# A change to a kernel

A Trainium2 kernel in Tile. Each change is traced through the code before it is run; then its result is given, and at the end why.

## The inputs

From the reference program:

~~~python
kernel_name = 'mk_conv_attn_hybrid_d2_conv_nchw384_2a8d00'
~~~

The reference program's inputs, by name, type and shape:

~~~text
x: float32 [8, 384, 32, 32]
L0_conv_qkv_w: float32 [384, 1152]
L0_conv_qkv_b: float32 [1152]
L0_conv_proj_w: float32 [384, 384]
L0_conv_proj_b: float32 [384]
L0_conv_mlp_w1: float32 [2, 192]
L0_conv_mlp_b1: float32 [192]
L0_conv_mlp_w2: float32 [192, 8]
L0_conv_mlp_b2: float32 [8]
L1_attn_qkv_w: float32 [1152, 384]
L1_attn_proj_w: float32 [384, 384]
L1_attn_proj_b: float32 [384]
L1_ffn_W1: float32 [1536, 384]
L1_ffn_b1: float32 [1536]
L1_ffn_W2: float32 [384, 1536]
L1_ffn_b2: float32 [384]
~~~

## The kernel

This version passes the check below. Parts that the changes do not touch are left out, as marked.

~~~python
from contextlib import ExitStack
import concourse.bass as bass
import concourse.tile as tile
from concourse import bass_isa, mybir
from concourse._compat import with_exitstack
from concourse.bass import ts
from concourse.masks import make_identity
F32 = mybir.dt.float32
F32R = mybir.dt.float32r
AF = mybir.ActivationFunctionType
ALU = mybir.AluOpType
AX = mybir.AxisListType
PSUM = bass.MemoryType.PSUM
DRAM = bass.MemoryType.DRAM
P = 128
QP = P // 2
B, C, IH, IW = 8, 384, 32, 32
N = IH * IW
KC = C // P
MT = N // P
HALF = 512
NH = N // HALF
# ... lines 23 to 28 left out
HC = HID // 2
# ... lines 30 to 33 left out
GROUPS = 32
H1, D1 = 6, 64
NP1 = H1 // 2
FF = 4 * C
FC = FF // P
# ... lines 39 to 43 left out
CUT = 4096.0
MASK = -4096
INT = mybir.dt.int32
class _Later:
    def __init__(self):
        self.due = []
    def after(self, steps, work):
        self.due.append([steps, work])
# ... lines 52 to 61 left out
def _pipeline(units, first, second):
    held = []
    for u in units:
        held.append((u, first(u)))
        if len(held) > LAG:
            second(*held.pop(0))
    for h in held:
        second(*h)
BLOCKS = [(pair, s) for pair in range(KC) for s in range(2)]
def _masked(nc, out, of):
# ... lines 72 to 86 stand in the diff
        size = 3 * KC * P
        self.slots = [
            t[:, at : at + size] for t in tiles for at in range(0, t.shape[1] - size + 1, size)
        ]
    def load(self, n):
        pair, s = BLOCKS[n]
        self.nc.sync.dma_start(
            self.slots[n % len(self.slots)].bitcast(F32),
            self.there[s * KC + pair].rearrange("p i k c -> p (i k c)"),
        )
    def products(self, n, i, out, part):
        w = self.slots[n % len(self.slots)].rearrange("p (i k c) -> p i k c", i=3, k=KC)
        for k in range(KC):
            for h in range(NH):
                self.nc.tensor.matmul(
                    out[:, h], w[:, i, k], part[k][:, ts(h, HALF)],
                    start=(k == 0 and i != 1), stop=(k == KC - 1 and i != 0),
                )
class _Shared:
    def __init__(self, tc, ctx):
        nc = tc.nc
        self.pool = ctx.enter_context(tc.tile_pool(name="s_pool", bufs=1))
        self.ps = ctx.enter_context(tc.tile_pool(name="s_ps", bufs=4, space=PSUM))
# ... lines 110 to 113 left out
    def mm2(self, name):
        return self.ps.tile([P, NH, HALF], F32, tag="p", name=name)
    def image(self, name):
        return self.pool.tile([P, KC, N], F32, tag="x", name=name)
    def weights(self, name):
        return self.pool.tile([P, KC * 3 * C], F32, tag="w", name=name)
class _Weights:
    def __init__(self, tc, ins, ready, there, shared):
        self.nc, self.ins, self.ready, self.shared = tc.nc, ins, ready, shared
        self.there = there
# ... lines 124 to 129 left out
    def add(self):
# ... lines 131 to 134 left out
        for at in range(0, 3 * C, 2 * HALF):
# ... lines 136 to 145 left out
        for at, n, pm in self.sums:
# ... lines 147 to 149 left out
    def heads(self, k):
# ... lines 151 to 153 left out
        nc.vector.tensor_reduce(hm, w, AX.X, ALU.add)
        nc.gpsimd.tensor_scalar(hm, hm, 1.0 / D1, 1.0, ALU.mult, ALU.mult)
        nc.gpsimd.tensor_sub(w, w, hm.unsqueeze(2).to_broadcast([P, 2 * H1, D1]))
    def store(self):
        self.nc.sync.dma_start(self.ready, self.w.rearrange("p k c -> p (k c)"))
# ... lines 159 to 166 stand in the diff
    def load_weights(self):
        w = self.shared.weights("wqkv")
        self.nc.sync.dma_start(w, self.ready)
        self.wqkv = w.rearrange("p (k c) -> p k c", k=KC)
    def load_image(self):
        self.image = self.shared.image("bx0")
        self.nc.sync.dma_start(self.image, self.x1[0].rearrange("(k p) n -> p k n", p=P))
def _layer0(tc, ins, x1, sums, shared, weights, beside):
# ... lines 175 to 178 left out
    with ExitStack() as ctx:
        const = ctx.enter_context(tc.tile_pool(name="a_const", bufs=1))
        qkp = ctx.enter_context(tc.tile_pool(name="a_qk", bufs=NP0))
        ep = ctx.enter_context(tc.tile_pool(name="a_e", bufs=9))
        small = ctx.enter_context(tc.tile_pool(name="a_small", bufs=2))
        dram = keep.enter_context(tc.tile_pool(name="a_dram", bufs=2, space=DRAM))
        mm2 = shared.mm2
        rsqrt = shared.rsqrt
        def etile(name, shape=(P, N), dtype=F32):
            return ep.tile(list(shape), dtype, tag="e", name=name)
        def flat2(t):
            return t.rearrange("p h q -> p (h q)")
        later = _Later()
# ... lines 192 to 194 left out
        v = const.tile([P, MT, H0, S0], F32, tag="v", name="v")
# ... lines 196 to 199 left out
        QT, QN = 32, 2 * HALF
        rel = etile("rel")
        w1 = const.tile([P, HID], F32, tag="w1", name="w1")
        b1 = const.tile([HC, 2], F32, tag="b1", name="b1")
        w2 = const.tile([HC, 2, QT], F32, tag="w2", name="w2")
        b2 = const.tile([P, 1], F32, tag="b2", name="b2")
        nc.vector.memset(rel, 0.0)
        nc.vector.memset(w2, 0.0)
# ... lines 208 to 213 left out
        with nc.allow_non_contiguous_dma(reason="a bias, once"):
            nc.scalar.dma_start(b1, ins["L0_conv_mlp_b1"].rearrange("(k p) -> p k", p=HC))
            nc.scalar.dma_start(
                w2[:, :, 0:H0], ins["L0_conv_mlp_w2"].rearrange("(k p) h -> p k h", p=HC)
# ... lines 218 to 229 left out
        plain = shared.weights("w0")[:, 0 : KC * 2 * C]
        wqk = plain.rearrange("p (k s h d) -> p k s h d", k=KC, s=2, d=S0)
# ... lines 232 to 317 left out
        def table_part(r, hids):
            pb = mm2(f"pb{r}")
            for k in range(2):
                for g in range(P // QT):
                    nc.tensor.matmul(
                        pb[ts(g, QT), 0], w2[:, k, :], hids[k, g // 2][:, g % 2],
                        start=(k == 0), stop=(k == 1),
                    )
            part = etile(f"part{r}", (P, HALF))
            nc.vector.tensor_scalar_add(backwards(part[:, HALF - 1 : HALF], HALF), pb[:, 0], b2)
            for g in range(P // QT):
                at = g * QN + r * HALF
                n = min(HALF, NREL - at)
                nc.sync.dma_start(
                    table[:, NREL - at - n : NREL - at],
                    part[g * QT : g * QT + H0, HALF - n : HALF],
                )
        def grow_load(h, c, staged):
            run = (WR - 1) * RW + IW
            wide = oT[:, staged, 0 : WR * RW] if staged else etile(f"wide{h}_{c}", (P, WR * RW))
# ... lines 338 to 344 left out
        def grow_turn(h, c, wide):
            last = (WR - 1) * RW + IW - 1
            turned = backwards(wide[:, last : last + 1], (RW, WR), IW)
            if c % 2 == 0:
                nc.scalar.copy(grow[:, h, ts(c, WR), :], turned)
            else:
                nc.vector.tensor_copy(grow[:, h, ts(c, WR), :], turned)
        def group_norm(b, xn):
            stats = small.tile([P, KC, NH, 6], F32, tag="gst", name=f"gst{b}")
            there = dram.tile([C, NH * 6], F32, tag="there", name=f"there{b}")
# ... lines 355 to 357 left out
            of = small.tile([GROUPS, C // GROUPS, 2], F32, tag="gof", name=f"gof{b}")
# ... lines 359 to 362 left out
            def gather():
                with nc.allow_non_contiguous_dma(reason="statistics"):
                    nc.sync.dma_start(
                        there.rearrange("(k p) s -> p k s", p=P),
                        stats.rearrange("p k h s -> p k (h s)"),
                    )
                    nc.sync.dma_start(
                        gs.rearrange("g n s -> g (n s)"),
                        there.rearrange("(g r) s -> g (r s)", g=GROUPS),
                    )
            def scatter():
                nc.vector.bn_aggr(mv, gs)
                nc.gpsimd.tensor_scalar(mv[:, 1:2], mv[:, 1:2], 1e-5, 0.0, ALU.add, ALU.add)
                nc.gpsimd.tensor_tensor(mv[:, 1:2], mv[:, 1:2], rsqrt[:GROUPS], ALU.pow)
                nc.gpsimd.tensor_scalar(
                    mv[:, 0:1], mv[:, 0:1], mv[:, 1:2], -1.0, ALU.mult, ALU.mult
                )
                nc.gpsimd.tensor_copy(of, mv.unsqueeze(1).to_broadcast([GROUPS, C // GROUPS, 2]))
                with nc.allow_non_contiguous_dma(reason="statistics"):
                    nc.sync.dma_start(
                        back.rearrange("(g r) s -> g (r s)", g=GROUPS),
                        of.rearrange("g r s -> g (r s)"),
                    )
                    nc.sync.dma_start(sc, back.rearrange("(k p) s -> p k s", p=P))
            def apply(engine=nc.gpsimd):
                for k in range(KC):
                    engine.tensor_scalar(
                        xn[:, k, :], xn[:, k, :], sc[:, k, 1:2], sc[:, k, 0:1], ALU.mult, ALU.add
# ... lines 391 to 394 left out
        def project_qk(b, xn):
# ... lines 396 to 398 left out
            for pair in range(NF0):
                t = qk[pair]
                for s in range(2):
# ... lines 402 to 413 left out
                    if s == 0:
                        nc.vector.tensor_scalar(
                            t[:, s], flat2(pq), bias, D0**-0.5, ALU.add, ALU.mult
                        )
                    else:
                        nc.scalar.activation(t[:, s], flat2(pq), AF.Identity, bias=bias)
                    later.step()
                for j in range(2):
                    nc.sync.dma_start(
                        qk[NF0][j * S0 + pair * FR : j * S0 + (pair + 1) * FR],
                        t[j * S0 + D0 : (j + 1) * S0],
                    )
# ... lines 426 to 433 stand in the diff
                self.qk = {}
            def tile(self, pair):
                if pair not in self.qk:
                    self.qk[pair] = qkp.tile([P, 2, N], F32, tag="qk", name=f"qk{self.b}_{pair}")
                return self.qk[pair]
            def high(self, k):
                return self.tile(k // 2)[:, k % 2]
            def mask(self, k):
                _masked(nc, self.high(k), self.xn[:, k])
            def highs(self):
                self.parts = [[], [], []]
                for k in range(KC):
                    t = etile(f"xh{self.b}_{k}", dtype=F32R)
                    nc.scalar.copy(t, self.high(k))
                    self.parts[0].append(t)
            def low(self, k):
                t = etile(f"xl{self.b}_{k}", dtype=F32R)
                nc.vector.tensor_sub(t, self.xn[:, k], self.high(k))
                self.parts[1].append(t)
            def mixed(self, k):
                t = etile(f"xd{self.b}_{k}", dtype=F32R)
                _mixed(nc, t, self.parts[1][k].bitcast(F32), self.high(k))
                self.parts[2].append(t)
            def project(self, cuts, n, order):
# ... lines 458 to 460 left out
                ps = mm2("pg" + name), mm2("pm" + name)
                for i in order:
                    cuts.products(n, i, ps[i // 2], self.parts[i])
                by = D0**-0.5 if s == 0 else 1.0
                nc.scalar.activation(
                    t, flat2(ps[1]), AF.Identity, scale=-by / CUT,
                    bias=bq[:, pair : pair + 1] if s == 0 else bqk[:, s, pair : pair + 1],
                )
                nc.vector.scalar_tensor_tensor(
                    t, flat2(ps[0]), by * (1.0 + 1.0 / CUT), t, ALU.mult, ALU.add
# ... lines 471 to 478 left out
        def project_v(b, xn, some=range(MT // 2)):
# ... lines 480 to 495 left out
        def scores(b, qk, u, weigh):
# ... lines 497 to 509 left out
            for j in range(2):
                e = etile(f"e{b}_{pair}_{h}_{m2}_{j}")
# ... lines 512 to 518 left out
            if finish is not None:
                finish()
            return es
        def weigh(b, u, es):
# ... lines 523 to 526 left out
            for i in range(2):
                for r in range(2):
                    keys = ts(r, QP)
                    for j in range(2):
                        nc.tensor.matmul(
                            po[ts(j, S0), r], v[keys, 2 * m2 + i, 2 * pair + j, :],
                            es[j][keys, ts(i, HALF)], start=(m2 == 0 and i == 0),
                            stop=(m2 == MT // 2 - 1 and i == 1),
                        )
            if m2 < MT // 2 - 1:
                return None
            o = oT[:, pair, ts(h, HALF)]
            nc.scalar.copy(o, po[:, 0])
# ... lines 540 to 544 left out
        def divide(b, pair):
# ... lines 546 to 557 left out
            def spread():
# ... lines 559 to 561 left out
                later.after(2, multiply)
            def multiply():
# ... lines 564 to 568 left out
                elif pair == NF0:
# ... lines 570 to 575 left out
            later.after(2 if pair == NF0 else 3, spread)
# ... lines 577 to 593 left out
        def project_out(b, res, pairs):
            for m in range(KC):
                products(b, m, pairs)
                nc.vector.scalar_tensor_tensor(
                    res[m], flat2(pps[b, m]), bp[:, m : m + 1], res[m], ALU.add, ALU.add
                )
                nc.sync.dma_start(x1[b][ts(m, P), :], res[m])
        units = [
            (pair, h, m2) for pair in range(NP0) for h in range(NH) for m2 in range(MT // 2)
        ]
        stages = group_norm(0, first)
        for stage in stages[:3]:
            stage()
        place_weights_qk()
        hids = [hidden(r) for r in range(2)]
        stages[3]()
        load_bias_qk()
        stages[4](nc.vector)
        load_weights_v_out()
        table_part(0, hids[0])
        later.after(1, lambda: table_part(1, hids[1]))
        nc.scalar.activation(tiny[:, 1:2], tiny[:, 0:1], AF.Exp)
        weights.load(*early)
        for at, work in (
            (2, weights.add), (4, weights.means), (5, weights.take), *(
                (at + k, lambda k=k, work=work: work(k))
                for at, work in ((5, weights.subtract), (7, weights.heads)) for k in range(KC)
            ), (10, weights.store),
        ):
            later.after(at, work)
        parts = [(h, c) for h in range(H0) for c in range(4)]
        waiting = []
        def grow_loads(n, staged=None):
            for _ in range(n):
                part = parts.pop(0)
                waiting.append((*part, grow_load(*part, staged)))
# ... lines 630 to 632 left out
        for i, n in enumerate((3, 3, 3, 3, 2, 2, 2, 2)):
            later.after(i + 3 + (i > 3), lambda n=n: grow_turns(n))
            later.after(i + 2, lambda n=n: grow_loads(n))
        for i in range(len(parts) - 20):
            later.after(i + 13, lambda: grow_turns(1))
            later.after(i + 10, lambda i=i: grow_loads(1, 1 + i % NF0))
        qk = project_qk(0, first)
# ... lines 640 to 649 stand in the diff
                done = held.pop(0) if len(held) == LAG else None
                held.append(
                    (u, scores(b, qk, u, lambda: weigh(b, *done) if done else None))
                )
                if i == (8 if b == 0 else 1) and b + 1 < B:
                    xn = load(b + 1)
                    for at, stage in zip((5, 6, 7, 10, 13), group_norm(b + 1, xn)):
                        later.after(at, stage)
                if i == 3 and b > 0:
                    project_out(b - 1, residuals(b - 1, etile), range(NF0))
                if b == B - 1:
                    for at, work in beside:
# ... lines 662 to 678 stand in the diff
                    ahead.mask(i - 26)
            def weigh_held():
                finish = weigh(b, *held.pop(0))
                if finish is not None:
                    finish()
# ... lines 684 to 694 left out
            for k in range(2):
                ahead.low(k)
            project_v(b + 1, xn, [0])
            weigh_held()
            ahead.low(2)
            weigh_held()
            ahead.mixed(0)
            project_v(b + 1, xn, [1])
            for k in range(1, KC):
                ahead.mixed(k)
# ... lines 705 to 718 left out
def _range_check(tc, sums, flag, temp):
# ... lines 720 to 727 left out
    def worst():
        nc.vector.tensor_scalar(good[0], good[0], -1.0, 1.0, ALU.mult, ALU.add)
# ... lines 730 to 738 left out
def _layer0_shifted(tc, ins, x1):
    nc = tc.nc
    x = ins["x"]
    with ExitStack() as ctx:
        const = ctx.enter_context(tc.tile_pool(name="g_const", bufs=1))
# ... lines 744 to 781 left out
        small = ctx.enter_context(tc.tile_pool(name="g_small", bufs=4))
# ... lines 783 to 861 left out
        def batch(b, xt):
# ... lines 863 to 867 left out
            def scores(u):
# ... lines 869 to 884 left out
                nc.vector.tensor_tensor_reduce(
                    out=e, in0=s, in1=grow[:, h, w0 : w0 + IH, :].rearrange("p w c -> p (w c)"),
                    scale=1.0, scalar=-3.4e38, op0=ALU.add, op1=ALU.max, accum_out=mx,
# ... lines 888 to 922 left out
            units = [
# ... lines 924 to 940 left out
def _relative_bias(tc, ins, grow):
    nc = tc.nc
    with ExitStack() as ctx:
        once = ctx.enter_context(tc.tile_pool(name="r_once", bufs=1))
        pool = ctx.enter_context(tc.tile_pool(name="r_pool", bufs=2))
        psum = ctx.enter_context(tc.tile_pool(name="r_psum", bufs=2, space=PSUM))
        dram = ctx.enter_context(tc.tile_pool(name="r_dram", bufs=1, space=DRAM))
# ... lines 948 to 950 left out
        w2 = once.tile([HC, 2, H0], F32, tag="w2", name="w2")
# ... lines 952 to 956 left out
        nc.sync.dma_start(w2, ins["L0_conv_mlp_w2"].rearrange("(k p) h -> p k h", p=HC))
        nc.sync.dma_start(b2, ins["L0_conv_mlp_b2"].unsqueeze(1))
        table = once.tile([H0, NREL], F32, tag="table", name="table")
        for at in range(0, NREL, HALF):
# ... lines 961 to 969 left out
            for k in range(2):
                nc.tensor.matmul(
                    pb[:, :n], w2[:, k, :], hid[:, k, :n], start=(k == 0), stop=(k == 1)
# ... lines 973 to 989 left out
def _layer1(tc, ins, x1, out, shared, start, there, before=None, check=None):
    nc = tc.nc
    with ExitStack() as ctx:
        def pool(name, bufs):
            return ctx.enter_context(tc.tile_pool(name=name, bufs=bufs, reuse_waits="tile"))
# ... lines 995 to 999 left out
        dram = ctx.enter_context(tc.tile_pool(name="b_dram", bufs=2, space=DRAM))
        later = _Later()
        mm2 = shared.mm2
        rsqrt, ones = shared.rsqrt, shared.ones
        def wtile(name, shape=(P, N), dtype=F32):
            return work.tile(list(shape), dtype, tag="w", name=name)
        def flat2(t):
            return t.rearrange("p h q -> p (h q)")
# ... lines 1008 to 1024 left out
        if before is not None:
            before[0](wtile)
# ... lines 1027 to 1031 left out
        wide = room = w1 = w2 = None
        def rest_of_pools():
            nonlocal wide, room, w1, w2
            if before is not None:
                before[1]()
            wide = pool("b_wide", 1)
            room = pool("b_room", 1)
            w1 = room.tile([P, KC, FF], F32R, tag="w1", name="w1")
            w2 = room.tile([P, FC, C], F32R, tag="w2", name="w2")
# ... lines 1041 to 1050 stand in the diff
        nc.vector.memset(heads, 0.0)
        for j in range(2):
            nc.vector.memset(heads[ts(j, D1), ts(j, 16)], 1.0)
        v = const.tile([P, MT, C], F32, tag="v", name="v")
        wv = const.tile([P, KC, C], F32, tag="wv", name="wv")
        nc.sync.dma_start(
# ... lines 1057 to 1059 left out
        def square(name, xt, k):
            sq = wtile(f"tsq{name}_{k}")
            nc.scalar.activation(sq, xt[:, k], AF.Square)
            return sq
        def chunks(xt):
            return [xt[:, k] for k in range(KC)]
        def fold(name, xt):
            xs, sqs, one = [], [], []
            def first():
                sqs.append(square(name, xt, 0))
                xs.append(wtile("tx" + name))
# ... lines 1071 to 1082 left out
        def token_sums(name, xs, sqs):
            pst = mm2("ts" + name)
            for k in range(len(xs)):
                for i, s in enumerate((xs[k], sqs[k])):
# ... lines 1087 to 1091 left out
            rows = wtile("tr" + name, (P, HALF))
            nc.scalar.copy(rows, pst[:, 0])
            d = dram.tile([4, HALF], F32, tag="ts", name="td" + name)
            nc.sync.dma_start(d, rows[0:P:32])
            c = small.tile([P, 2, MT], F32, tag="tc", name="tc" + name)
            with nc.allow_non_contiguous_dma(reason="statistics"):
                nc.sync.dma_start(
                    c, bass.AP(d.tensor, d.offset, [[MT, P], [N, 2], [1, MT]])
                )
            return c
        def token_stats(name, c):
            nc.gpsimd.tensor_scalar(c, c, 1.0 / C, 1.0, ALU.mult, ALU.mult)
            mean, var = c[:, 0], c[:, 1]
            sq = small.tile([P, MT], F32, tag="tq", name="tq" + name)
            nc.gpsimd.tensor_mul(sq, mean, mean)
            nc.gpsimd.tensor_sub(var, var, sq)
            nc.gpsimd.tensor_scalar(var, var, 1e-5, 0.0, ALU.add, ALU.add)
            nc.gpsimd.tensor_tensor(var, var, rsqrt.to_broadcast([P, MT]), ALU.pow)
        def project_qk(b, pair, s, xt, dst, sq, step=True, middle=None):
            pq = mm2(f"pq{b}_{pair}_{s}")
            order = [(k, h) for k in range(KC) for h in range(NH)]
            for k, h in order if middle is None else sorted(order, key=lambda kh: kh[1]):
                if middle is not None and (k, h) == (0, 1):
# ... lines 1115 to 1119 left out
            def take():
                t = qkp.tile([P, N], F32, tag="qk", name=f"qk{b}_{pair}_{s}")
                if s == 0:
                    nc.vector.tensor_copy(t, flat2(pq))
                else:
                    nc.vector.tensor_copy(
                        t.rearrange("c (m p) -> c p m", m=MT),
                        flat2(pq).rearrange("c (p m) -> c p m", m=MT),
                    )
                dst[pair, s] = t
                q = wtile(f"qsq{b}_{pair}_{s}")
                nc.scalar.activation(q, flat2(pq), AF.Square)
                sq[pair, s] = q
# ... lines 1133 to 1136 left out
        class Parts:
            def __init__(self, b, xt):
                self.b, self.xt = b, xt
                self.high, self.low, self.mixed = [], [], []
                self.places = [("w2", 0)] if b - 1 < NG else [("w2", 0), ("w1", 0)]
                self.tiles = {}
            def place(self, name):
                if not self.places:
                    return wtile(f"{name}{self.b}", dtype=F32R)
                tag, n = self.places.pop(0)
                if n == 0:
                    self.tiles[tag] = room.tile([P, 4, N], F32R, tag=tag, name=f"p{tag}_{self.b}")
                if n < 3:
                    self.places.insert(0, (tag, n + 1))
                return self.tiles[tag][:, n]
            def cut_high(self, k):
# ... lines 1153 to 1159 stand in the diff
            def mix(self, k):
                self.mixed.append(self.place(f"xd{k}_"))
                _mixed(nc, self.mixed[k], self.low[k].bitcast(F32), self.high[k].bitcast(F32))
        def project_cut(b, n, parts, dst, sq, step=True, middle=None, order=(2, 0, 1)):
            pair, s = BLOCKS[n]
            name = f"{b}_{pair}_{s}"
            ps = mm2("pg" + name), mm2("pm" + name)
            for at, i in enumerate(order):
                if middle is not None and at == 2:
                    middle()
                cuts.products(n, i, ps[i // 2], (parts.high, parts.low, parts.mixed)[i])
# ... lines 1171 to 1188 stand in the diff
            later.step()
        def head_sums(b, pair, sq, d):
            pst = mm2(f"hs{b}_{pair}")
            for s in range(2):
                for h in range(NH):
                    nc.tensor.matmul(
                        pst[ts(2 * s + h, 32), 0], heads, sq[pair, s][:, ts(h, HALF)],
                        start=True, stop=True,
                    )
            rows = wtile(f"hr{b}_{pair}", (P, HALF))
            nc.scalar.copy(rows, pst[:, 0])
            nc.sync.dma_start(d[pair], rows[0:P:16])
        def normalise_qk(b, pair, qk, d, kc, steps):
# ... lines 1202 to 1205 left out
            with nc.allow_non_contiguous_dma(reason="statistics"):
                nc.sync.dma_start(c, spread(d[pair]))
                nc.gpsimd.tensor_scalar(c, c, D1**0.5 / (D1 - 1), 0.0, ALU.mult, ALU.add)
                nc.gpsimd.tensor_tensor(c, c, rsqrt.to_broadcast(list(c.shape)), ALU.pow)
                nc.sync.dma_start(spread(r), c)
                for h in range(NH):
                    nc.sync.dma_start(
                        kc[ts(h, P // 2), pair],
                        bass.AP(
                            r.tensor, r.offset + (4 + 2 * h) * HALF,
                            [[MT, P // 2], [HALF, 2], [1, MT]],
                        ),
                    )
            def apply():
                rq = wtile(f"rq{b}_{pair}")
# ... lines 1221 to 1227 left out
                later.after(
                    steps[1], lambda: nc.vector.tensor_mul(qk[pair, 0], qk[pair, 0], rq)
                )
            later.after(steps[0], apply)
        def project_v(b, xt, m2, c=None, copy=nc.vector.tensor_copy):
            pv = mm2(f"pv{b}_{m2}")
            for i in range(2):
                for k in range(KC):
                    nc.tensor.matmul(
                        pv[:, i, 0:C],
                        xt[:, k].rearrange("c (p m) -> c m p", m=MT)[:, 2 * m2 + i],
                        wv[:, k], start=(k == 0), stop=(k == KC - 1),
                    )
            if c is None:
                copy(v[:, 2 * m2 : 2 * m2 + 2], pv[:, :, 0:C])
# ... lines 1243 to 1247 left out
        def scale_v(c, m2):
            for m in (2 * m2, 2 * m2 + 1):
                nc.gpsimd.tensor_scalar(v[:, m], v[:, m], c[:, 1, m : m + 1], 1.0, ALU.mult, ALU.mult)
        def sign_weights(name, weights, chunks, size):
# ... lines 1252 to 1254 left out
            def load():
                for g in range(NG):
                    raw.append(wtile(f"raw{name}{g}", (P, chunks, size)))
# ... lines 1258 to 1260 left out
            def total(g):
                nc.vector.tensor_reduce(mine[:, g : g + 1], raw[g], AX.XY, ALU.add)
# ... lines 1263 to 1266 left out
            def sign(g):
                w = weights()
# ... lines 1269 to 1422 left out
        def store(b, xt, k, cols=slice(0, N)):
            nc.sync.dma_start(
                out[b, ts(k, P)].rearrange("p h w -> p (h w)")[:, cols], xt[:, k, cols]
            )
        def layer_norm(b, xt, c):
            high = wide.tile([P, KC, N], F32R, tag="o", name=f"un{b}")
# ... lines 1429 to 1434 left out
            shift, scale = wtile(f"ls{b}"), wtile(f"lc{b}")
# ... lines 1436 to 1438 left out
            def scaled(k):
                nc.vector.tensor_mul(un[k], xt[:, k], scale)
# ... lines 1441 to 1443 left out
            def low(k):
                t = work.tile([P, N], F32R, tag="w", name=f"lun{b}_{k}")
                nc.vector.tensor_sub(t, un[k], high[:, k].bitcast(F32))
                parts.append((high[:, k], t))
            def begin():
                scaled(0)
                shifted(0)
# ... lines 1451 to 1477 left out
        def feed_forward_1(b, un, between):
            y1, py = [], {}
            parts = small.tile([P, FC], F32, tag="parts1", name=f"parts1_{b}")
# ... lines 1481 to 1492 left out
            for m in range(FC):
# ... lines 1494 to 1496 left out
                y = wtile(f"y1_{b}_{m}")
# ... lines 1498 to 1502 left out
        class Supply:
# ... lines 1504 to 1506 left out
            def gelu(self, k):
                if k < FC:
                    nc.scalar.activation(self.ys[k], self.ys[k], AF.Gelu, scale=self.r)
            def split(self, k):
                if k >= FC:
                    return
                y = self.ys[k]
                high = work.tile([P, N], F32R, tag="w", name=f"hy{self.b}_{k}")
                low = work.tile([P, N], F32R, tag="w", name=f"ly{self.b}_{k}")
                nc.vector.tensor_scalar_min(high, y, QTOP)
                nc.vector.scalar_tensor_tensor(
                    low, y, QTOP, high.bitcast(F32), ALU.min, ALU.subtract
                )
                self.parts[k] = high, low
        def feed_forward_2(b, supply, between, xt):
            py = [mm2(f"y2p{b}_{m}") for m in range(KC)]
            def products(k, m):
                for i in range(2):
                    for h in range(NH):
                        nc.tensor.matmul(
                            py[m][:, h], w2[:, k, ts(m, P)], supply.parts[k][i][:, ts(h, HALF)],
                            start=(k == 0 and i == 0), stop=(k == FC - 1 and i == 1),
                        )
            for k in range(FC):
                if k < FC - 2:
# ... lines 1532 to 1537 left out
            for m in range(KC):
                for k in (FC - 2, FC - 1):
# ... lines 1540 to 1546 left out
            def add(k):
                if k == 0:
                    quant_scale(top)
                nc.vector.tensor_scalar(y2[:, k], y2[:, k], top, QTOP, ALU.mult, ALU.min)
                nc.vector.scalar_tensor_tensor(
                    xt[:, k], y2[:, k], -QTOP, xt[:, k], ALU.max, ALU.add
                )
                store(b, xt, k)
            for k in range(KC):
                later.after(k + 1, lambda k=k: add(k))
        def head_rows(b):
            return dram.tile([NP1, 8, HALF], F32, tag="hs", name=f"hd{b}")
        def attention_inputs(b, xt, rest=(), sums=None, parts=None):
            d, qk, sq = head_rows(b), {}, {}
            kc = kc_tile(b)
            if sums is None:
                sums = chunks(xt), [square(f"a{b}", xt, k) for k in range(KC)]
            tk = token_sums(f"a{b}", *sums)
            def head(pair, *steps):
                head_sums(b, pair, sq, d)
                normalise_qk(b, pair, qk, d, kc, steps)
# ... lines 1568 to 1571 left out
            for n, (pair, s) in enumerate(BLOCKS):
                if parts is None:
                    project_qk(b, pair, s, xt, qk, sq)
                else:
                    project_cut(b, n, parts, qk, sq)
                    if n < 2:
                        cuts.load(n + 4)
                    if n == 0:
                        rest_of_units()
# ... lines 1581 to 1587 stand in the diff
                project_v(b, xt, m2, tk)
            head(NP1 - 1, 4, 4)
            return qk, kc
        def kc_tile(b):
            return small.tile([P, NP1, 2, MT], F32, tag="kc", name=f"kc{b}")
        units = [
            (pair, h, m2) for pair in range(NP1) for h in range(NH) for m2 in range(MT // 2)
        ]
        xt = first
        for name, weights, shape, at, totals, means, signs in (
            ("L1_ffn_W1T", lambda: w1, (KC, FF // NG), 2, (5, 5, 5, 6, 6), 8, (9, 9, 9, 10, 10)),
            ("L1_ffn_W2T", lambda: w2, (FC, C // NG), 7, (10, 11, 12, 13, 14), 16, (17, 18, 19, 22, 23)),
        ):
            stages = sign_weights(name, weights, *shape)
            later.after(at, stages[0])
            later.after(means, stages[2])
            for g in range(NG):
                later.after(totals[g], lambda g=g, stages=stages: stages[1](g))
                later.after(signs[g], lambda g=g, stages=stages: stages[3](g))
        later.after(26, store_w2)
        later.after(1, rest_of_pools)
        qk, kc = attention_inputs(0, xt)
        behind = cuts = parts = None
        for b in range(B):
# ... lines 1612 to 1614 left out
            if b == 1 and check is not None:
                for i, stage in enumerate(check(wtile)):
                    later.after(2 * i + 5, stage)
            held = []
            for i, u in enumerate(units):
# ... lines 1620 to 1623 left out
                if done and done[0] == (NP1 - 2, NH - 1, MT // 2 - 1):
                    divide(b, oT, range(NP1 - 1))
                later.step()
                if i == 3:
                    if behind is not None:
# ... lines 1629 to 1632 left out
                    if more:
                        *ahead_sums, stages = fold(f"a{b + 1}", ahead)
                        for at, stage in zip((13, 14, 15, 19, 20), stages):
                            later.after(at - i, stage)
                    if more and b > 0:
                        if cuts is None:
                            cuts = _Cut(
                                nc, there,
# ... lines 1641 to 1648 left out
                        for k, at in enumerate((8, 10, 12)):
                            later.after(at - i, lambda k=k, parts=parts: parts.cut_high(k))
                        for k, at in enumerate((16, 17, 18)[: 1 if ffn else KC]):
                            later.after(at - i, lambda k=k, parts=parts: parts.cut_low(k))
                        for k, at in enumerate(() if ffn else (19, 21, 22)):
                            later.after(at - i, lambda k=k, parts=parts: parts.mix(k))
            if not more:
# ... lines 1656 to 1659 left out
                project_out(b, oT, xt, lambda m, cols: store(b, xt, m, cols), parts=NH)
                break
            if not ffn:
# ... lines 1663 to 1669 left out
                behind = lambda b=b, oT=oT, xt=xt: project_out(
                    b, oT, xt, lambda m, _: store(b, xt, m)
                )
            else:
                nqk, sq, d, nkc = {}, {}, head_rows(b + 1), kc_tile(b + 1)
                def project(n, step=True, middle=None, order=(2, 0, 1)):
                    if b == 0:
                        return project_qk(b + 1, *BLOCKS[n], ahead, nqk, sq, step, middle)
                    return project_cut(b + 1, n, parts, nqk, sq, step, middle, order)
                def normalise(pair, *steps):
                    normalise_qk(b + 1, pair, nqk, d, nkc, steps)
# ... lines 1681 to 1700 left out
                two = wtile(f"two{b}")
# ... lines 1702 to 1709 left out
                    )),
                )
                if b > 0:
                    cuts.load(5)
                tk = fc[1]
# ... lines 1715 to 1722 stand in the diff
                    take = project(3, step=False)
                    normal()
                    take()
                else:
                    take = project(4, step=False)
                    normal(1)
                    take()
                    take = project(5, step=False)
# ... lines 1731 to 1746 stand in the diff
                else:
                    project_v(b + 1, ahead, 1, copy=nc.scalar.copy)
                quant_scale(top)
                supply = Supply(b, y1, top)
                supply.gelu(0)
# ... lines 1752 to 1755 left out
                else:
                    project_v(b + 1, ahead, 2, copy=nc.scalar.copy)
                    supply.gelu(1)
                    supply.split(0)
                supply.split(1)
# ... lines 1761 to 1768 stand in the diff
                    elif k > 4 and (k - 5) % 2 == 0:
                        scale_v(tk, (k - 5) // 2)
                feed_forward_2(b, supply, between_2, xt)
            xt, qk, kc = ahead, nqk, nkc
@with_exitstack
def tile_conv_attn_hybrid(ctx: ExitStack, tc: tile.TileContext, ins, out):
    dram = ctx.enter_context(tc.tile_pool(name="x1", bufs=1, space=DRAM))
    x1 = dram.tile([B, C, N], F32, tag="x1", name="x1")
    ready = dram.tile([P, KC * 3 * C], F32, tag="ready", name="ready")
    there = dram.tile([len(BLOCKS), P, 3, KC, P], F32, tag="there", name="there1")
# ... lines 1779 to 1781 left out
    with ExitStack() as main, tc.manual_schedule():
        shared = _Shared(tc, main)
        start = _Start(tc, ready, x1, shared)
        before = _layer0(
            tc, ins, x1, sums, shared, _Weights(tc, ins, ready, there, shared),
            [(5, start.load_weights), (6, start.load_image)],
        )
        _layer1(
            tc, ins, x1, out, shared, start, there, before,
# ... lines 1791 to 1793 left out
    with tc.If(out_of_range > 0):
        _layer0_shifted(tc, ins, x1)
        with ExitStack() as again, tc.manual_schedule():
# ... lines 1797 to 1800 left out
            _layer1(tc, ins, x1, out, shared, start, there)
# ... lines 1802 to 1834 left out
~~~

## The check

Each version is built for the chip and then run in the instruction-level simulator with its race detector on. The run must end, and the outputs must be finite and agree with the reference within bounds. A version can fail by a data race, a semaphore race, a deadlock, NaN or inf, wrong values, a read of memory that it has not written, or a refusal by the build. The simulator fills memory that was never written with NaN and refuses most reads of bytes that still belong to an earlier tile. Tile gives a tile its slot at its first write; tiles of one tag take their slots in the order in which the code first writes them, while other ready work may be reordered; a deadlock over slots is found when the kernel is built.

## Change 1, to the kernel above

~~~diff
--- before.py
+++ after.py
@@ -72,15 +72,28 @@
     nc.vector.tensor_single_scalar(out.bitcast(INT), of.bitcast(INT), MASK, op=ALU.bitwise_and)
 def _mixed(nc, out, low, high):
     nc.vector.scalar_tensor_tensor(out, low, -CUT, high, ALU.mult, ALU.add)
-def _cut_weights(nc, k, w, high, low, mixed, there):
-    _masked(nc, high, w)
-    nc.vector.tensor_sub(low, w, high)
-    _mixed(nc, mixed, low, high)
-    nc.vector.tensor_scalar_mul(low, low, CUT)
-    for i, part in enumerate((high, low, mixed)):
+def _cut_weights(nc, k, w, tile, there):
+    parts = {}
+    def store(i):
         nc.sync.dma_start(
-            there[:, :, i, k].rearrange("n p c -> p n c"), part.rearrange("p (n c) -> p n c", c=P)
+            there[:, :, i, k].rearrange("n p c -> p n c"),
+            parts[i].rearrange("p (n c) -> p n c", c=P),
         )
+    def high():
+        parts[0] = tile("ch")
+        _masked(nc, parts[0], w)
+        store(0)
+    def low():
+        parts[1] = tile("cl")
+        nc.vector.tensor_sub(parts[1], w, parts[0])
+    def mixed():
+        parts[2] = tile("cd")
+        _mixed(nc, parts[2], parts[1], parts[0])
+        store(2)
+    def scaled():
+        nc.vector.tensor_scalar_mul(parts[1], parts[1], CUT)
+        store(1)
+    return [high, low, mixed, scaled]
 class _Cut:
     def __init__(self, nc, there, *tiles):
         self.nc, self.there = nc, there
@@ -159,8 +172,8 @@
     def load_part(self, k, w):
         at = k * 3 * C
         self.nc.sync.dma_start(w, self.ready[:, at : at + 2 * C])
-    def cut(self, k, w, *parts):
-        _cut_weights(self.nc, k, w, *parts, self.there)
+    def cut(self, k, w, tile):
+        return _cut_weights(self.nc, k, w, tile, self.there)
 class _Start:
     def __init__(self, tc, ready, x1, shared):
         self.nc, self.ready, self.x1, self.shared = tc.nc, ready, x1, shared
@@ -426,8 +439,8 @@
             return qk
         BB = len(BLOCKS) // 2
         cut = dram.tile([len(BLOCKS), P, 3, KC, P], F32, tag="cut", name="cut", bufs=1)
-        def cut_tiles(name):
-            return [etile(f"{i}{name}")[:, 0 : 2 * C] for i in ("ch", "cl", "cd")]
+        def cut_tile(name):
+            return etile(name)[:, 0 : 2 * C]
         class Ahead:
             def __init__(self, b, xn):
                 self.b, self.xn = b, xn
@@ -640,10 +653,11 @@
         project_v(0, first)
         nc.gpsimd.tensor_scalar(bq, bqk[:, 0], D0**-0.5, 1.0, ALU.mult, ALU.mult)
         for k in range(KC):
-            later.after(
-                18 + 3 * k,
-                lambda k=k: _cut_weights(nc, k, plain[:, ts(k, 2 * C)], *cut_tiles(f"0{k}"), cut),
+            stages = _cut_weights(
+                nc, k, plain[:, ts(k, 2 * C)], lambda name, k=k: cut_tile(f"{name}0{k}"), cut
             )
+            for i, stage in enumerate(stages):
+                later.after(20 + 4 * k + i, stage)
         for b in range(B):
             held = []
             for i, u in enumerate(units):
@@ -662,17 +676,21 @@
                         if at == i:
                             work()
                 later.step()
-                if i == 26 and b == 0:
+                if i == len(units) - 1 and b == 0:
                     cuts = _Cut(
                         nc, cut, shared.pool.tile([P, KC * 3 * C], F32R, tag="w", name="wc")
                     )
                     for n in range(BB):
                         cuts.load(n)
-                if b == 1 and i in (17, 20, 23):
-                    k = (i - 17) // 3
-                    t = etile(f"cw{k}")[:, 0 : 2 * C]
-                    weights.load_part(k, t)
-                    later.after(3, lambda k=k, t=t: weights.cut(k, t, *cut_tiles(f"1{k}")))
+                if b in (1, 2, 3) and i == 16:
+                    t = cut_tile(f"cw{b}")
+                    weights.load_part(b - 1, t)
+                    for at, stage in enumerate(
+                        weights.cut(
+                            b - 1, t, lambda name, b=b, t=t: t if name == "cl" else cut_tile(f"{name}1{b}")
+                        )
+                    ):
+                        later.after(3 + at, stage)
                 if b + 1 < B and i >= 26 and i < 26 + KC:
                     if i == 26:
                         ahead = Ahead(b + 1, xn)
@@ -1041,10 +1059,11 @@
         w2_there = dram.tile([P, FC * C], F32, tag="w2", name="w2_there", bufs=1)
         def store_w2():
             nc.sync.dma_start(w2_there, w2.rearrange("p k c -> p (k c)").bitcast(F32))
-        def load_w2(b):
-            t = room.tile([P, FC, C], F32R, tag="w2", name=f"w2_{b}")
-            nc.sync.dma_start(t.rearrange("p k c -> p (k c)").bitcast(F32), w2_there)
-            return t
+        def load_w2(t, k):
+            nc.sync.dma_start(
+                t[:, k : k + 2].rearrange("p k c -> p (k c)").bitcast(F32),
+                w2_there[:, k * C : (k + 2) * C],
+            )
         tiny = const.tile([P, 2], F32, tag="tiny", name="tiny")
         nc.gpsimd.memset(tiny, 0.0)
         heads = const.tile([P, 32], F32, tag="heads", name="heads")
@@ -1153,7 +1172,7 @@
                 t = wtile(f"xm{self.b}_{k}")
                 _masked(nc, t, self.xt[:, k])
                 self.high.append(self.place(f"xh{k}_"))
-                nc.scalar.copy(self.high[k], t)
+                nc.vector.tensor_copy(self.high[k], t)
             def cut_low(self, k):
                 self.low.append(self.place(f"xl{k}_"))
                 nc.vector.tensor_sub(self.low[k], self.xt[:, k], self.high[k].bitcast(F32))
@@ -1171,18 +1190,17 @@
             def take():
                 t = qkp.tile([P, N], F32, tag="qk", name="qk" + name)
                 to = t if s == 0 else t.rearrange("c (m p) -> c p m", m=MT)
-                of = [
-                    flat2(p) if s == 0 else flat2(p).rearrange("c (p m) -> c p m", m=MT)
-                    for p in ps
-                ]
-                nc.scalar.activation(to, of[1], AF.Identity, scale=-1.0 / CUT)
-                nc.vector.scalar_tensor_tensor(to, of[0], 1.0 + 1.0 / CUT, to, ALU.mult, ALU.add)
+                of = flat2(ps[0])
+                if s == 1:
+                    of = of.rearrange("c (p m) -> c p m", m=MT)
+                q = wtile("qsq" + name)
+                sq[pair, s] = q
+                nc.scalar.activation(q, flat2(ps[1]), AF.Identity, scale=-1.0 / CUT)
+                if s == 1:
+                    q = q.rearrange("c (p m) -> c p m", m=MT)
+                nc.vector.scalar_tensor_tensor(to, of, 1.0 + 1.0 / CUT, q, ALU.mult, ALU.add)
                 dst[pair, s] = t
-                q = wtile("qsq" + name)
-                nc.scalar.activation(
-                    q if s == 0 else q.rearrange("c (p m) -> c p m", m=MT), to, AF.Square
-                )
-                sq[pair, s] = q
+                nc.scalar.activation(q, to, AF.Square)
             if not step:
                 return take
             take()
@@ -1581,7 +1599,7 @@
                 if (pair, s) == (0, 1):
                     token_stats(f"a{b}", tk)
                 if s == 0 and pair > 0:
-                    head(pair - 1, *((3, 3 if parts is None else 2) if pair == 1 else (5, 4)))
+                    head(pair - 1, *((5, 4) if pair > 1 else (3, 3) if parts is None else (2, 4)))
             if parts is None:
                 rest_of_units()
             for m2 in range(MT // 2):
@@ -1715,8 +1733,11 @@
                 un, begin, normal = layer_norm(b, xt, fc[0])
                 project(first_now + 1)
                 take = project(first_now + 2, step=False)
-                begin()
+                if b == 0:
+                    begin()
                 take()
+                if b > 0:
+                    begin()
                 later.step()
                 head_sums(b + 1, 0, sq, d)
                 if b == 0:
@@ -1731,16 +1752,17 @@
                     normal(2)
                     take()
                     normal(3)
-                    w2 = load_w2(b)
+                    w2 = room.tile([P, FC, C], F32R, tag="w2", name=f"w2_{b}")
                 def between_1(m):
                     if m == 2:
                         normalise(0, 5, 2)
                     elif m == 4:
                         head_sums(b + 1, 1, sq, d)
-                        normalise(1, 5, 3)
+                        normalise(1, *((8, 3) if b else (5, 3)))
                     elif m == 6 and b > 0:
                         head_sums(b + 1, 2, sq, d)
-                        normalise(2, 5, 3)
+                    if m % 2 == 0 and b > 0:
+                        load_w2(w2, m)
                 y1, top = feed_forward_1(b, un, between_1)
                 if b == 0:
                     project(4)
@@ -1761,8 +1783,9 @@
                 supply.gelu(2)
                 project_v(b + 1, ahead, MT // 2 - 1, copy=nc.scalar.copy)
                 def between_2(k):
-                    if k == 0 and b == 0:
-                        head_sums(b + 1, 2, sq, d)
+                    if k == 0:
+                        if b == 0:
+                            head_sums(b + 1, 2, sq, d)
                         normalise(2, 6, 3)
                     elif k == 4:
                         token_stats(f"a{b + 1}", tk)
~~~

### Trace

1. The diff in order.
- `_cut_weights` becomes four stages (high, low, mixed, scaled) with tiles taken per stage; it touches DRAM `cut` or `there` and the "e" tag.
- `cut` and `cut_tiles` become `cut` returning stages and `cut_tile`.
- Batch 0 stages move to `20 + 4 * k + i`, and the `wc` load from i == 26 to the last unit.
- The L1 weight cuts move to b = 1, 2, 3 at i == 16, with "cl" aliasing the loaded tile.
- `load_w2` becomes six chunk loads in `between_1`.
- `cut_high` copies on VectorE.
- `take` stages through `q`.
- Head steps become (2, 4).
- `begin` goes after `take` for b > 0.
- `normalise(1)` and `normalise(2)` are delayed.

2. Stage data flow in `_cut_weights`. `high` writes parts[0] from w and stores it. `low` writes parts[1] = w - parts[0]. `mixed` reads parts[1] and parts[0]. `scaled` multiplies parts[1] by CUT and stores it. In the old code mixed also used the unscaled low, and the scaling came afterwards. The order is kept, so slots 0, 1, 2 of `there[:, :, i, k]` hold the same values. The `parts` dict is created per call, so the three k do not share it.

3. Does `t if name == "cl" else ...` destroy w too early? With parts[1] = t and w = t, `tensor_sub(t, t, parts[0])` is in place with the same address pattern, element for element. `_masked` has read w one stage earlier, and `mixed` reads only parts. The lambda binds `b=b, t=t`. After stage 2 nothing reads w. `tensor_sub` has two inputs, and the Trainium skill's VectorE page excludes 2x_2P for `tensor_tensor`, so the split-half overlap hazard does not arise. `tensor_scalar_mul(parts[1], parts[1])` is in place in full, and the old line had the same operands. Closed.

4. Are all batch 0 cuts traced before `cuts.load(n)`? There are six BLOCKS. D0 and S0 lie in left-out lines, but i reaches 26 + KC - 1 = 28 inside the loop, and the unit count is 8 * NP0, so at least 32. Due values: k = 0 gives 20, 21, 22, 23; k = 1 gives 24 to 27; k = 2 gives 28, 29, 30, 31. They are registered before the b loop, which steps once per unit: i = 0 is the first step, i = 31 the thirty-second. Whether `step` counts down before or after testing, work due at 31 runs at i = 30 or i = 31. The line `later.step()` precedes `if i == len(units) - 1 and b == 0`, so the last scaled store is traced before the first load. Tile then orders the DRAM read after the write. The margin is thin but sufficient.

5. `wc` takes tag "w" in the shared pool (bufs=1), held by `w0`, of which `plain` is a view. The last readers of `plain` are `high` and `low` for k = 2, due 28 and 29, before i = 31. The slot is released by earlier work. The products using `wc` stand after the loop, where `ahead` is projected.

6. Does the "e" tag (9 slots) overfill? In batch 0 the old call held three cut tiles at once; now ch, cl, cd of one k live over four steps, and the next high comes after `scaled`. Peak is 3, plus stores draining. In batches 1 to 3 the old peak was cw plus three, with the next cw loaded at the same step as the previous cut; now it is cw plus ch plus cd. For i = 16 the stages fall at about 19 to 22, clear of the masks at 26 and of the nine `ahead` tiles after the loop. Residuals at i == 3 are earlier. The pressure falls.

7. L1 `there` coverage: b = 1, 2, 3 gives k = 0, 1, 2, and B = 8, so all KC rows are written in layer 0. `ready` is stored by `weights.store`, due 10 in batch 0, before `load_part` in batch 1. `_layer1` reads `there` only later.

8. `load_w2` chunks. The calls are at m = 0, 2, 4, 6, 8, 10, writing k..k+1, up to 10..11: all FC = 12 rows. `w2 = room.tile(...)` stands in the else branch at `_layer1` level, so `feed_forward_2` sees the rebound name. The old occupant of tag "w2" is the parts tile [P, 4, N] of `project_cut`; `take = project(5, step=False)` is traced before the tile is written. Its last readers are earlier matmuls, so the first DMA waits on finished work and no cycle forms. Does `feed_forward_1` call its callback for every m? Its loop body is left out; the callback serves m = 2, 4, 6 and the loop is `for m in range(FC)`, so nothing printed restricts it. DRAM slice `k * C : (k + 2) * C` is 768 columns, matching 2 x 384.

9. `take`: ACT writes flat `q` from `ps[1]`; `scalar_tensor_tensor` reads PSUM `ps[0]` and SBUF `q`. The Trainium skill's PSUM page allows at most one PSUM tensor input on VectorE, and there is one. For s == 1, `of`, `q` and `to` all have shape c p m, and q's "c (p m)" matches ps[0]'s permutation. `sq[pair, s] = q` is set before `q` is rebound to the view, so head sums get the full tile. Square then writes `q` in permuted order from `to`, the same layout as before. Read of q by VectorE then write by ACT: Tile orders it.

10. `cut_high` copy: fp32 in, F32R out, SBUF to SBUF on VectorE. The bits are already masked, so a copy on either engine yields the same values; the F32R tag is written by the copy as before.

11. Head (2, 4): total 6 steps, was 5. After head(0), blocks 3, 4, 5 give three steps, and four `project_v` calls follow. Is qk[0, 0] scaled before unit 0? The uncut path uses (3, 3), also 6, through the same loop with the same block count. The stepping inside `project_v` is in left-out lines, but it serves both paths. Total 6 therefore fits in the printed structure, apart from what `rest_of_units` steps, which is not shown.

12. `normalise(1, 8, 3)` from m = 4: apply near the end of the first feed forward, multiply three steps on; pair 1 is first used at unit 8 of the next batch. `normalise(2, 6, 3)` from k = 0 of `feed_forward_2`: nine steps, twelve k available, pair 2 used from unit 16. For b > 0 `head_sums(2)` is traced at m == 6, before. In batch 0 the calls keep their values.

13. Work slots: the pair 1 `rq` overlaps all twelve y1 tiles for b > 0. Batch 0 carries two qsq tiles of pair 2 until k == 0, so the count looks no higher, though the pool size is left out. `begin` after `take` moves un tiles later, and `normal(1)` still follows `begin`.

14. Forecast: no printed line loses an order or reads an unwritten byte. The riskiest access is `cuts.load(n)` in batch 0, closed by `later.step()` ahead of it; left over are work-slot counts and the step count before unit 0. A pass is expected.

Verdict before the run: it passes the check (chance of passing: 82 in 100).

### Result

The version passed the check. It also gave the right result on a Trainium2 chip.

## Why change 1 passed

A near version deadlocked:

~~~text
DeadlockException: Deadlock detected!
Tile ly1_0_12313 (needed by I-12315, InstTensorScalarPtr from kernel.py::1535) is waiting for a slot of tag 'w' of pool 'b_work' (bufs=16); all of that tag's slots are held by hy1_0_12312, qsq2_2_0_12020, qsq2_2_1_12050, rq2_1_12250, y1_1_0_12097, y1_1_10_12267, y1_1_11_12284, y1_1_1_12101, y1_1_2_12104, y1_1_3_12129, y1_1_4_12145, y1_1_5_12178, y1_1_6_12194, y1_1_7_12211, y1_1_8_12230, y1_1_9_12247.
If the tiles on a line above must be live at the same time, raise bufs= for their tag or give some of them another tag.
  line 1851, in kernel: with _tile.TileContext(nc) as tc:
~~~

From that version to this one:

~~~diff
--- before.py
+++ after.py
@@ -1759,5 +1759,7 @@
                     elif m == 4:
                         head_sums(b + 1, 1, sq, d)
-                        normalise(1, 5, 5 if b else 3)
+                        normalise(1, *((8, 3) if b else (5, 3)))
+                    elif m == 6 and b > 0:
+                        head_sums(b + 1, 2, sq, d)
                     if m % 2 == 0 and b > 0:
                         load_w2(w2, m)
@@ -1783,5 +1785,6 @@
                 def between_2(k):
                     if k == 0:
-                        head_sums(b + 1, 2, sq, d)
+                        if b == 0:
+                            head_sums(b + 1, 2, sq, d)
                         normalise(2, 6, 3)
                     elif k == 4:
~~~

The place most easily broken is tag 'w' of pool 'b_work' (16 slots) when `supply.split` first writes its pairs.

In the near version the message lists all sixteen holders: twelve `y1_1_*`, `hy1_0`, `rq2_1`, and `qsq2_2_0` and `qsq2_2_1`. `ly1_0` then finds no slot. The two `qsq` tiles were read by `head_sums(b + 1, 2, sq, d)` only at `k == 0` of `between_2`, which the code writes after the first split. Under `tc.manual_schedule()` each engine issues in code order, and PE's matmuls of `products(0, m)`, which read `ly1_0`, come before those of `head_sums` at `k == 0`, so the release stood behind the write that needed it.

Here `elif m == 6 and b > 0:` still calls `head_sums(b + 1, 2, sq, d)` inside `feed_forward_1`; only `normalise(2, 6, 3)` moved to `k == 0`. Both `qsq` tiles are free before the split. At `ly1_0`, twelve `y1`, one `hy` and at most one `rq` of pair 1 make 14, and `ly1_0` is the fifteenth.

The near version also had `normalise(1, 5, 5 if b else 3)` against `(8, 3)` here. Either edit alone was not run; the `head_sums` move accounts for two slots by count.

The rule is the issue order that `tc.manual_schedule()` fixes for each engine, plus the message's `bufs=16`. The near version produced no program. The passing one was also right on the chip.

The trace in hindsight. Step 12 came closest: "For b > 0 `head_sums(2)` is traced at m == 6, before" is the deciding line, but it was used only for the order of reads, not for slots.

Step 13 named the right tag and the right tiles, yet closed on a guess, "the count looks no higher, though the pool size is left out". It never added the `hy` and `ly` tiles of the split. The message gives 16 slots, and the sum for b = 1 is 15 with `ly1_0`.

Step 6 is false in one point: it gives an old peak "In batches 1 to 3", but the old line `if b == 1 and i in (17, 20, 23):` made all three cuts in batch 1, so in batches 2 and 3 the cut tiles are new load on tag "e" and the pressure there does not fall. Steps 8, 11 and 12 rested partly on left-out lines: the callback for each m, and the number of steps available. The pass settles the doubts about work slots and about steps before unit 0 for this build.

To carry over. When a change delays a consumer in a software-pipelined Tile kernel, count the live tiles of its tag at the next burst of first writes, and, where the count exceeds `bufs`, check that enough held tiles have a last reader that does not stand behind a write of that burst.
